# Residual group norm and per-image dynamic 3x3 convolution with projections

A Trainium2 kernel in raw Bass, and a series of changes to it. Each change is traced through the code, then its result is given.

The kernel handles 32 images in a software pipeline, in which step `i` convolves image `i`, makes `f` of image `i + 1`, takes and projects the statistics of image `i + 2` and writes out image `i - 1`. The sync engine loads `X` into four slots and stores `RES`. The scalar engine makes means, squares and evacuations, Pool builds the dynamic weights as fp16 high and low parts and the low part of `f`, the vector engine makes maxima, norms, the low parts of `Y` and results, and the tensor engine runs all matmuls through fixed PSUM banks. `S` stacks the high part of `f` on lanes 0 to 63 and the low part on lanes 64 to 127, in two parity slots. Order between engines comes from counting semaphores, and in the pipeline their awaited values grow with the image index.

## The reference

~~~python
import numpy as np
import jax
import jax.numpy as jnp
def _softmax(x, axis=-1):
    return jax.nn.softmax(x, axis=axis)
def _gelu(x):
    return jax.nn.gelu(x, approximate=True)
def _silu(x):
    return jax.nn.silu(x)
def _sigmoid(x):
    return jax.nn.sigmoid(x)
def _layernorm(x, axis=-1, eps=1e-05):
    m = jnp.mean(x, axis=axis, keepdims=True)
    v = jnp.var(x, axis=axis, keepdims=True)
    return (x - m) / jnp.sqrt(v + eps)
def _scatter_add(tgt, idx, src, axis=0):
    return tgt.at[idx].add(src)
def _segment_sum(src, seg, n):
    return jax.ops.segment_sum(src, seg, n)
kernel_name = 'mk_conv_preact_d1_conv_nchw512_r2_c320a2'
def setup_inputs(seed: int=0):
    np.random.seed(seed)
    _w = jnp.asarray
    def _rec_inputs():
        import jax
        import jax.numpy as jnp
        _gk = jax.random.key(seed)
        x = -9.26e-05 + 0.9999 * jax.random.normal(jax.random.fold_in(_gk, 1), (32, 256, 48, 48), jnp.float32)
        return x
    x = _rec_inputs()
    def _L0_conv_setup():
        import jax, jax.numpy as jnp
        import numpy as np
        K = 3
        M = 4
        key = jax.random.key(seed)
        ks = jax.random.split(key, 10)
        N, C, H, W = (32, 256, 48, 48)
        Cm = C // M
        P = 256
        sc = 0.05
        x = jax.random.normal(ks[0], (N, C, H, W), jnp.float32)
        Wc = jax.random.normal(ks[1], (Cm, C), jnp.float32) * sc
        bc = jax.random.normal(ks[2], (Cm,), jnp.float32) * sc
        Wkk = jax.random.normal(ks[3], (K * K,), jnp.float32) * sc
        bkk = jax.random.normal(ks[4], (K * K,), jnp.float32) * sc
        Wck = jax.random.normal(ks[5], (Cm, 2), jnp.float32) * sc
        bck = jax.random.normal(ks[6], (Cm,), jnp.float32) * sc
        b_ad = jax.random.normal(ks[7], (Cm,), jnp.float32) * sc
        Wf = jax.random.normal(ks[8], (P, Cm), jnp.float32) * sc
        bf = jax.random.normal(ks[9], (P,), jnp.float32) * sc
        return {'x': x, 'Wc': Wc, 'bc': bc, 'Wkk': Wkk, 'bkk': bkk, 'Wck': Wck, 'bck': bck, 'b_ad': b_ad, 'Wf': Wf, 'bf': bf}
    _L0_conv_all = _L0_conv_setup()
    _L0_conv_in = {k: v for k, v in _L0_conv_all.items() if k in ('Wc', 'bc', 'Wkk', 'bkk', 'Wck', 'bck', 'b_ad', 'Wf', 'bf')}
    del _L0_conv_all
    return {'x': x, 'L0_conv_Wc': _L0_conv_in['Wc'], 'L0_conv_bc': _L0_conv_in['bc'], 'L0_conv_Wkk': _L0_conv_in['Wkk'], 'L0_conv_bkk': _L0_conv_in['bkk'], 'L0_conv_Wck': _L0_conv_in['Wck'], 'L0_conv_bck': _L0_conv_in['bck'], 'L0_conv_b_ad': _L0_conv_in['b_ad'], 'L0_conv_Wf': _L0_conv_in['Wf'], 'L0_conv_bf': _L0_conv_in['bf']}
def reference(x, L0_conv_Wc, L0_conv_bc, L0_conv_Wkk, L0_conv_bkk, L0_conv_Wck, L0_conv_bck, L0_conv_b_ad, L0_conv_Wf, L0_conv_bf):
    import jax
    import jax.numpy as jnp
    def _L0_conv_ref(x, Wc, bc, Wkk, bkk, Wck, bck, b_ad, Wf, bf):
        import jax, jax.numpy as jnp
        import numpy as np
        K = 3
        M = 4
        N, C, H, W = x.shape
        Cm = Wc.shape[0]
        k = K
        pad = (k - 1) // 2
        f = jax.nn.relu(jnp.einsum('oc,nchw->nohw', Wc, x) + bc[None, :, None, None])
        gk1 = jax.nn.relu(jnp.mean(x, axis=(2, 3)) @ Wc.T + bc)
        g_kern = (gk1[:, :, None] * Wkk[None, None, :] + bkk[None, None, :]).reshape(N, Cm, k, k)
        xm = x.reshape(N, C, k, H // k, k, W // k).max(axis=(3, 5))
        sk = jax.nn.relu(jnp.einsum('oc,nckl->nokl', Wc, xm) + bc[None, :, None, None])
        gs = jnp.stack([g_kern, sk], axis=2)
        dynW = jax.nn.relu(jnp.einsum('oj,ncjkl->nockl', Wck, gs) + bck[None, :, None, None, None])
        def conv_one(fn, wn):
            return jax.lax.conv_general_dilated(fn[None], wn, window_strides=(1, 1), padding=[(pad, pad), (pad, pad)])[0]
        y = jax.vmap(conv_one)(f, dynW) + b_ad[None, :, None, None]
        out = jnp.einsum('oc,nchw->nohw', Wf, y) + bf[None, :, None, None]
        return out
    def _gn(v, G=32, eps=1e-05):
        B_, C_, H_, W_ = v.shape
        g = v.reshape(B_, G, C_ // G, H_, W_)
        m = jnp.mean(g, axis=(2, 3, 4), keepdims=True)
        s = jnp.var(g, axis=(2, 3, 4), keepdims=True)
        return ((g - m) / jnp.sqrt(s + eps)).reshape(v.shape)
    def _ln_c(v, eps=1e-06):
        m = jnp.mean(v, axis=1, keepdims=True)
        s = jnp.var(v, axis=1, keepdims=True)
        return (v - m) / jnp.sqrt(s + eps)
    def _ln_t(v, eps=1e-05):
        m = jnp.mean(v, axis=-1, keepdims=True)
        s = jnp.var(v, axis=-1, keepdims=True)
        return (v - m) / jnp.sqrt(s + eps)
    def _to_tokens(v):
        B_, C_, H_, W_ = v.shape
        return v.reshape(B_, C_, H_ * W_).transpose(0, 2, 1)
    def _from_tokens(t, like):
        B_, C_, H_, W_ = like.shape
        return t.transpose(0, 2, 1).reshape(B_, C_, H_, W_)
    x = x + _L0_conv_ref(_gn(x), L0_conv_Wc, L0_conv_bc, L0_conv_Wkk, L0_conv_bkk, L0_conv_Wck, L0_conv_bck, L0_conv_b_ad, L0_conv_Wf, L0_conv_bf)
    return x
_drawn_inputs = setup_inputs
def setup_inputs(seed=0):
    import zlib
    import numpy as np
    out = dict(_drawn_inputs(seed))
    spreads = {}
    factors = {'L0_conv_bc': 4.168,
     'L0_conv_Wkk': 64.0,
     'L0_conv_bkk': 8.0,
     'L0_conv_b_ad': 8.0,
     'L0_conv_bf': 4.329}
    for name, (base, spread) in spreads.items():
        noise = np.random.default_rng([zlib.crc32(name.encode()), seed]).standard_normal(out[name].shape)
        drawn = base * np.exp(spread * noise) if base else spread * noise
        out[name] = jnp.asarray(drawn.astype(out[name].dtype))
    for name, factor in factors.items():
        out[name] = (out[name] * factor).astype(out[name].dtype)
    return out
~~~

## The kernel

This version passes the check below.

~~~python
from contextlib import ExitStack
import numpy as np
import concourse.bass as bass
import concourse.mybir as mybir
from concourse.alu_op_type import AluOpType as ALU
ACT = mybir.ActivationFunctionType
F32 = mybir.dt.float32
F32R = mybir.dt.float32r
F16 = mybir.dt.float16
I32 = mybir.dt.int32
AX = mybir.AxisListType
P = 128
HALVES = 2
SIDE = 48
PIX = SIDE * SIDE
C = P * HALVES
CM = 64
K = 3
TAPS = K * K
BLOCK = SIDE // K
GROUP = 8
EPS = 1e-5
HROWS = SIDE // 2
HPIX = HROWS * SIDE
CHUNKS = 3
CROWS = HROWS // CHUNKS
CPIX = CROWS * SIDE
LEFT = 2
PITCH = LEFT + SIDE + 2
RING = 4
UNITS = 3
UPIX = PIX // UNITS
SLOTS = 3
MEAN, NEG = TAPS, TAPS + 1
FEATS = TAPS + 2
XN_BOUND = 136.0
F16_SAFE = 30000.0
EXPONENT_BITS = 0x7F800000
BANK = 512
CONV_BANKS = (0, 1)
UNIT_BANKS = (2, 4)
F_BANKS = (2, 3, 6)
STATS_BANK = 7
def wait(eng, sem, images, add=0, per=1):
    value = images * per + add
    if not isinstance(value, int) or value > 0:
        eng.wait_ge(sem, value)
def build(nc, x, wc_nat, wc_t, wf_t, bc, b_ad, bf, wkk, bkk, wck, bck, group_avg, out):
    N = x.shape[0]
    assert N % RING == 0 and N >= 3 * RING
    ctx = ExitStack()
    with ctx:
        def sb(name, shape, dt=F32):
            return ctx.enter_context(nc.sbuf_tensor(name, shape, dt))
        def sem(name):
            return ctx.enter_context(nc.semaphore(name))
        wcn = sb("wcn", [P, C])
        wct = sb("wct", [P, HALVES, P])
        wft = sb("wft", [P, HALVES, P])
        wf_hi = sb("wf_hi", [P, HALVES, P], F32R)
        wf_lo = sb("wf_lo", [P, HALVES, P], F32R)
        bcs = sb("bcs", [P, 1])
        bads = sb("bads", [P, 1])
        bfs = sb("bfs", [P, HALVES])
        out_bias = sb("out_bias", [P, HALVES])
        kk = sb("kk", [P, 2, TAPS])
        ck = sb("ck", [P, 3, CM])
        gavg = sb("gavg", [P, P])
        bnd = sb("bnd", [P, 16])
        X = sb("X", [P, RING, HALVES, PIX])
        RES = sb("RES", [P, 2, HALVES, PIX])
        unused = sb("unused", [P, 2, HALVES, PIX], mybir.dt.bfloat16)
        feats = sb("feats", [P, 2, HALVES, FEATS])
        proj_in = sb("proj_in", [P, 2, HALVES, FEATS])
        neg_mean = sb("neg_mean", [P, 2])
        sq = sb("sq", [P, 2])
        norm = sb("norm", [P, 2, 5])
        wcn_t = sb("wcn_t", [P, 2, HALVES, P])
        pool_g = sb("pool_g", [P, 2, TAPS])
        mean_act = sb("mean_act", [P, 2, TAPS + 1])
        f_bias = sb("f_bias", [P, 2])
        dyn_a = sb("dyn_a", [P, TAPS, CM])
        dyn_b = sb("dyn_b", [P, TAPS, CM])
        dyn_hi = sb("dyn_hi", [P, 2, TAPS, CM], F16)
        dyn_lo = sb("dyn_lo", [P, 2, TAPS, CM], F16)
        f32 = sb("f32", [P, 2, HROWS, SIDE])
        f_lo = sb("f_lo", [P, 2, HROWS, SIDE], F16)
        S = sb("S", [P, 2, SIDE + 2, PITCH], F16)
        Y = sb("Y", [P, 2, 2, HPIX], F32R)
        Yf = Y[:].bitcast(F32)
        ps = ctx.enter_context(nc.psum_tensor("ps", [P, 8, BANK], F32))
        pst = ps[:, STATS_BANK, :]
        const_in = sem("const_in")
        setup_dve = sem("setup_dve")
        pads_zero = sem("pads_zero")
        bound_all = sem("bound_all")
        bias_mm = sem("bias_mm")
        weights_ready = sem("weights_ready")
        loaded = [[sem(f"loaded_{b}_{t}") for t in range(HALVES)] for b in range(RING)]
        stored = [[sem(f"stored_{b}_{t}") for t in range(HALVES)] for b in range(2)]
        means = sem("means")
        maxima = sem("maxima")
        gmean_mm = sem("gmean_mm")
        neg_ready = sem("neg_ready")
        squares = sem("squares")
        gvar_mm = sem("gvar_mm")
        var_ready = sem("var_ready")
        std_ready = sem("std_ready")
        norm_step = sem("norm_step")
        wcn_ready = sem("wcn_ready")
        proj_mm = sem("proj_mm")
        relu_ready = sem("relu_ready")
        fbias_ready = sem("fbias_ready")
        gains_ready = sem("gains_ready")
        dyn_step = sem("dyn_step")
        dyn_ready = sem("dyn_ready")
        f_mm = sem("f_mm")
        f_evac = sem("f_evac")
        flo_ready = sem("flo_ready")
        f_moved = sem("f_moved")
        f_stacked = sem("f_stacked")
        conv_mm = sem("conv_mm")
        y_hi = sem("y_hi")
        y_lo = sem("y_lo")
        out_mm = sem("out_mm")
        result = sem("result")
        xd = x.rearrange("n (p t) f -> n p t f", t=HALVES)
        od = out.rearrange("n (p t) f -> n p t f", t=HALVES)
        DYN_STEPS, NORM_STEPS, OUT_UNITS = 5, 2, HALVES * UNITS
        CONSTS = 15
        def over_images(eng, step):
            for i in range(-2, RING):
                step(i, i % RING)
            with eng.Fori(1, N // RING - 1) as body:
                for u in range(RING):
                    step(body * RING + u, u)
            for i in range(N - RING, N + 1):
                step(i, i % RING)
        def inside(i):
            return not isinstance(i, int) or 0 <= i < N
        def wait_loaded(eng, i, u, t):
            b = (u + 2) % RING
            if isinstance(i, int):
                eng.wait_ge(loaded[b][t], 16 * ((i + 2) // RING + 1))
            else:
                eng.wait_ge(loaded[b][t], i * 4 + (4 * (2 - b) + 16))
        block = ctx.enter_context(nc.Block())
        @block.sync
        def _(sp):
            for lo in (0, CM):
                sp.dma_start(wcn[lo:lo + CM, :], wc_nat).then_inc(const_in, 16)
                sp.dma_start(wct[:, :, lo:lo + CM], wc_t).then_inc(const_in, 16)
                sp.dma_start(wft[lo:lo + CM, :, :], wf_t).then_inc(const_in, 16)
                sp.dma_start(bcs[lo:lo + CM, :], bc).then_inc(const_in, 16)
                sp.dma_start(bads[lo:lo + CM, :], b_ad).then_inc(const_in, 16)
            sp.dma_start(kk[:, 0, :], wkk).then_inc(const_in, 16)
            sp.dma_start(kk[:, 1, :], bkk).then_inc(const_in, 16)
            sp.dma_start(ck[:, 0:2, :], wck).then_inc(const_in, 16)
            sp.dma_start(ck[:, 2, :], bck).then_inc(const_in, 16)
            sp.dma_start(bfs[:], bf).then_inc(const_in, 16)
            for t in range(HALVES):
                sp.dma_start(X[:, 0, t, :], xd[0, :, t, :]).then_inc(loaded[0][t], 16)
            def step(i, u):
                prev, new = i - 1, i + 3
                for t in range(HALVES):
                    if inside(prev):
                        wait(sp, result, prev, UNITS * (t + 1), OUT_UNITS)
                    if inside(new):
                        sp.dma_start(X[:, (u - 1) % RING, t, :], xd[new, :, t, :]) \
                            .then_inc(loaded[(u - 1) % RING][t], 16)
                    if inside(prev):
                        sp.dma_start(od[prev, :, t, :], RES[:, (u - 1) % 2, t, :]) \
                            .then_inc(stored[(u - 1) % 2][t], 16)
            over_images(sp, step)
            for b in range(2):
                for t in range(HALVES):
                    sp.wait_ge(stored[b][t], 16 * (N // 2))
        @block.gpsimd
        def _(pool):
            nc.gpsimd.memset(feats[:], 0.0).then_inc(pads_zero, 1)
            nc.gpsimd.memset(S[:], 0.0).then_inc(pads_zero, 1)
            pool.wait_ge(setup_dve, 3)
            nc.gpsimd.partition_all_reduce(bnd[:, 2:3], bnd[:, 1:2], P, bass.bass_isa.ReduceOp.max) \
                .then_inc(bound_all, 1)
            pool.wait_ge(weights_ready, 1)
            def step(i, u):
                j, par = i + 1, (u + 1) % 2
                if not inside(j):
                    return
                wait(pool, gains_ready, j, 1)
                wait(pool, dyn_ready, j, 0, 2)
                w0 = ck[:, 0:1, :].to_broadcast([P, TAPS, CM])
                w1 = ck[:, 1:2, :].to_broadcast([P, TAPS, CM])
                b0 = ck[:, 2:3, :].to_broadcast([P, TAPS, CM])
                g = pool_g[:, par, :].unsqueeze(2).to_broadcast([P, TAPS, CM])
                s = mean_act[:, par, 0:TAPS].unsqueeze(2).to_broadcast([P, TAPS, CM])
                nc.gpsimd.tensor_tensor(dyn_a[:], w0, g, ALU.mult).then_inc(dyn_step, 1)
                nc.gpsimd.tensor_tensor(dyn_b[:], w1, s, ALU.mult).then_inc(dyn_step, 1)
                wait(pool, dyn_step, j, 2, DYN_STEPS)
                nc.gpsimd.tensor_tensor(dyn_a[:], dyn_a[:], dyn_b[:], ALU.add).then_inc(dyn_step, 1)
                wait(pool, dyn_step, j, 3, DYN_STEPS)
                nc.gpsimd.tensor_tensor(dyn_a[:], dyn_a[:], b0, ALU.add).then_inc(dyn_step, 1)
                wait(pool, dyn_step, j, 4, DYN_STEPS)
                wait(pool, f_evac, j, CHUNKS, CHUNKS)
                nc.gpsimd.tensor_tensor(f_lo[:, par], f32[:, par],
                                        S[:, par, 1:1 + HROWS, LEFT:LEFT + SIDE], ALU.subtract) \
                    .then_inc(flo_ready, 1)
                nc.gpsimd.tensor_scalar(dyn_b[:], dyn_a[:], 0.0, None, ALU.max).then_inc(dyn_step, 1)
                nc.gpsimd.tensor_scalar(dyn_hi[:, par], dyn_a[:], 0.0, None, ALU.max).then_inc(dyn_ready, 1)
                wait(pool, dyn_step, j, 5, DYN_STEPS)
                wait(pool, dyn_ready, j, 1, 2)
                nc.gpsimd.tensor_tensor(dyn_lo[:, par], dyn_b[:], dyn_hi[:, par], ALU.subtract) \
                    .then_inc(dyn_ready, 1)
            over_images(pool, step)
        @block.scalar
        def _(act):
            act.dma_start(gavg[:], group_avg).then_inc(const_in, 16)
            act.wait_ge(pads_zero, 2)
            def step(i, u):
                j, par = i + 1, (u + 1) % 2
                if inside(j):
                    wait(act, fbias_ready, j, 1)
                    for c in range(CHUNKS):
                        rows = slice(CROWS * c, CROWS * (c + 1))
                        src = ps[:, F_BANKS[c], 0:CPIX].rearrange("p (r w) -> p r w", w=SIDE)
                        wait(act, f_mm, j, c + 1, CHUNKS)
                        nc.scalar.activation(S[:, par, 1 + CROWS * c:1 + CROWS * (c + 1), LEFT:LEFT + SIDE],
                                             src, ACT.Relu, bias=f_bias[:, par:par + 1])
                        nc.scalar.activation(f32[:, par, rows, :], src, ACT.Relu,
                                             bias=f_bias[:, par:par + 1]).then_inc(f_evac, 1)
                s, sb_, spar = i + 2, (u + 2) % RING, u % 2
                if inside(s):
                    for t in range(HALVES):
                        wait_loaded(act, i, u, t)
                        nc.scalar.activation(unused[:, 0, t], X[:, sb_, t, :], ACT.Identity,
                                             scale=1.0 / PIX, accum_out=feats[:, spar, t, MEAN:MEAN + 1]) \
                            .then_inc(means, 1)
                def y_high(c):
                    wait(act, conv_mm, i, c + 1, CHUNKS)
                    for h in range(2):
                        lanes = slice(CM * h, CM * (h + 1))
                        nc.scalar.activation(Y[lanes, u % 2, h, CPIX * c:CPIX * (c + 1)],
                                             ps[lanes, CONV_BANKS[(CHUNKS * u + c) % 2], 0:CPIX],
                                             ACT.Copy).then_inc(y_hi, 1)
                if inside(i):
                    y_high(0)
                if inside(s):
                    wait(act, neg_ready, s, 1)
                    nc.scalar.activation(unused[:, 1].rearrange("p t f -> p (t f)"), X[:, sb_].rearrange("p t f -> p (t f)"), ACT.Square,
                                         bias=neg_mean[:, spar:spar + 1],
                                         accum_out=sq[:, spar:spar + 1]).then_inc(squares, 1)
                if inside(i):
                    y_high(1)
                if inside(s):
                    wait(act, var_ready, s, 1)
                    nc.scalar.activation(norm[:, spar, 1:2], norm[:, spar, 0:1], ACT.Sqrt) \
                        .then_inc(std_ready, 1)
                if inside(i):
                    y_high(2)
            over_images(act, step)
        @block.vector
        def _(dve):
            done = [0]
            def link(ins):
                done[0] += 1
                ins.then_inc(setup_dve, 1)
                dve.wait_ge(setup_dve, done[0])
            def pow2_below(col):
                c = bnd[:, col:col + 1].bitcast(I32)
                link(nc.vector.tensor_scalar(c, c, EXPONENT_BITS, None, ALU.bitwise_and))
            dve.wait_ge(const_in, 16 * (CONSTS + 1))
            dve.wait_ge(pads_zero, 2)
            link(nc.vector.tensor_reduce(bnd[:, 0:1], wcn[:], AX.X, ALU.add, apply_absolute_value=True))
            link(nc.vector.tensor_reduce(bnd[:, 15:16], bcs[:], AX.X, ALU.add, apply_absolute_value=True))
            link(nc.vector.scalar_tensor_tensor(out=bnd[:, 1:2], in0=bnd[:, 0:1], scalar=XN_BOUND,
                                                in1=bnd[:, 15:16], op0=ALU.mult, op1=ALU.add))
            dve.wait_ge(bound_all, 1)
            link(nc.vector.tensor_scalar(bnd[:, 3:4], bnd[:, 2:3], 1e-20, 1.0 / F16_SAFE, ALU.max, ALU.mult))
            link(nc.vector.reciprocal(bnd[:, 4:5], bnd[:, 3:4]))
            pow2_below(4)
            link(nc.vector.reciprocal(bnd[:, 5:6], bnd[:, 4:5]))
            link(nc.vector.tensor_reduce(bnd[:, 6:8], kk[:], AX.X, ALU.max, apply_absolute_value=True))
            link(nc.vector.tensor_reduce(bnd[:, 8:11], ck[:], AX.X, ALU.max, apply_absolute_value=True))
            link(nc.vector.scalar_tensor_tensor(out=bnd[:, 11:12], in0=bnd[:, 2:3], scalar=bnd[:, 6:7],
                                                in1=bnd[:, 7:8], op0=ALU.mult, op1=ALU.add))
            link(nc.vector.scalar_tensor_tensor(out=bnd[:, 11:12], in0=bnd[:, 11:12], scalar=bnd[:, 8:9],
                                                in1=bnd[:, 10:11], op0=ALU.mult, op1=ALU.add))
            link(nc.vector.scalar_tensor_tensor(out=bnd[:, 11:12], in0=bnd[:, 2:3], scalar=bnd[:, 9:10],
                                                in1=bnd[:, 11:12], op0=ALU.mult, op1=ALU.add))
            link(nc.vector.tensor_scalar(bnd[:, 11:12], bnd[:, 11:12], 1e-20, 1.0 / F16_SAFE, ALU.max, ALU.mult))
            link(nc.vector.reciprocal(bnd[:, 12:13], bnd[:, 11:12]))
            pow2_below(12)
            link(nc.vector.reciprocal(bnd[:, 13:14], bnd[:, 12:13]))
            dve.wait_ge(bias_mm, 1)
            link(nc.vector.tensor_tensor(out_bias[:], pst[:, 0:HALVES], bfs[:], ALU.add))
            link(nc.vector.tensor_scalar(wft[:], wft[:], bnd[:, 5:6], bnd[:, 13:14], ALU.mult, ALU.mult))
            link(nc.vector.tensor_copy(wf_hi[:], wft[:]))
            link(nc.vector.tensor_tensor(wf_lo[:], wft[:], wf_hi[:].bitcast(F32), ALU.subtract))
            link(nc.vector.tensor_scalar(wct[:], wct[:], bnd[:, 4:5], None, ALU.mult))
            link(nc.vector.tensor_scalar(bcs[:], bcs[:], bnd[:, 4:5], None, ALU.mult))
            link(nc.vector.tensor_scalar(kk[:, 0, :], kk[:, 0, :], bnd[:, 5:6], None, ALU.mult))
            link(nc.vector.tensor_scalar(ck[:], ck[:], bnd[:, 12:13], None, ALU.mult))
            link(nc.vector.tensor_scalar(ck[:, 1, :], ck[:, 1, :], bnd[:, 5:6], None, ALU.mult))
            nc.vector.memset(bnd[:, 14:15], 1.0).then_inc(weights_ready, 1)
            def y_low(i, u, c):
                for h in range(2):
                    src, dst = slice(CM * h, CM * (h + 1)), slice(CM * (1 - h), CM * (2 - h))
                    wait(dve, y_hi, i, 2 * c + h + 1, 2 * CHUNKS)
                    ins = nc.vector.tensor_tensor(Y[dst, u % 2, h, CPIX * c:CPIX * (c + 1)],
                                                  ps[src, CONV_BANKS[(CHUNKS * u + c) % 2], 0:CPIX],
                                                  Yf[src, u % 2, h, CPIX * c:CPIX * (c + 1)], ALU.subtract)
                ins.then_inc(y_lo, 1)
            def unit(j, u, k):
                t, part = divmod(k, UNITS)
                bank = UNIT_BANKS[k % 2]
                span = slice(UPIX * part, UPIX * (part + 1))
                if part == 0 and not (isinstance(j, int) and j < 2):
                    if isinstance(j, int):
                        dve.wait_ge(stored[u % 2][t], 16 * (j // 2))
                    else:
                        dve.wait_ge(stored[u % 2][t], j * 8 - 8 * (u % 2))
                wait(dve, out_mm, j, k + 1, OUT_UNITS)
                nc.vector.scalar_tensor_tensor(
                    out=RES[:, u % 2, t, span].rearrange("p (b f) -> p b f", b=2),
                    in0=ps[:, bank:bank + 2, 0:UPIX // 2], scalar=out_bias[:, t:t + 1],
                    in1=X[:, u, t, span].rearrange("p (b f) -> p b f", b=2),
                    op0=ALU.add, op1=ALU.add).then_inc(result, 1)
            def step(i, u):
                j, par, s, spar, sb_ = i + 1, (u + 1) % 2, i + 2, u % 2, (u + 2) % RING
                prev, pu = i - 1, (u - 1) % RING
                if inside(prev):
                    y_low(prev, pu, 2)
                if inside(s):
                    for t in range(HALVES):
                        wait_loaded(dve, i, u, t)
                        blocks = X[:, sb_, t, :].rearrange("p (k h l w) -> p k l h w", k=K, h=BLOCK, l=K)
                        nc.vector.tensor_reduce(
                            feats[:, spar, t, 0:TAPS].rearrange("p (k l) -> p k l", k=K),
                            blocks, AX.XY, ALU.max).then_inc(maxima, 1)
                if inside(prev):
                    unit(prev, pu, 0)
                if inside(j):
                    top, bottom = slice(1, 1 + HROWS), slice(1 + HROWS, 1 + SIDE)
                    cols = slice(LEFT, LEFT + SIDE)
                    wait(dve, flo_ready, j, 1)
                    nc.vector.tensor_copy(S[0:CM, par, bottom, cols], S[CM:P, par, top, cols]) \
                        .then_inc(f_moved, 1)
                    nc.vector.tensor_copy(S[CM:P, par, bottom, cols], f_lo[CM:P, par])
                    wait(dve, f_moved, j, 1)
                    nc.vector.tensor_copy(S[CM:P, par, top, cols], f_lo[0:CM, par]).then_inc(f_stacked, 1)
                if inside(s):
                    wait(dve, gmean_mm, s, 1)
                    nc.vector.tensor_scalar(neg_mean[:, spar:spar + 1], pst[:, 0:1], -1.0, None, ALU.mult) \
                        .then_inc(neg_ready, 1)
                if inside(prev):
                    unit(prev, pu, 1)
                if inside(i):
                    y_low(i, u, 0)
                if inside(prev):
                    unit(prev, pu, 2)
                if inside(prev):
                    unit(prev, pu, 3)
                if inside(i):
                    y_low(i, u, 1)
                if inside(prev):
                    unit(prev, pu, 4)
                    unit(prev, pu, 5)
                if inside(s):
                    var, std, r0, e, half = (norm[:, spar, q:q + 1] for q in range(5))
                    wait(dve, gvar_mm, s, 1)
                    nc.vector.tensor_scalar(var, pst[:, 1:2], 1.0 / PIX, EPS, ALU.mult, ALU.add) \
                        .then_inc(var_ready, 1)
                    wait(dve, neg_ready, s, 1)
                    wait(dve, maxima, s, HALVES, HALVES)
                    wait(dve, means, s, HALVES, HALVES)
                    nc.vector.tensor_scalar(proj_in[:, spar], feats[:, spar], neg_mean[:, spar:spar + 1],
                                            None, ALU.add)
                    wait(dve, std_ready, s, 1)
                    nc.vector.reciprocal(r0, std).then_inc(norm_step, 1)
                    wait(dve, norm_step, s, 1, NORM_STEPS + 1)
                    nc.vector.scalar_tensor_tensor(out=e, in0=r0, scalar=var, in1=r0,
                                                   op0=ALU.mult, op1=ALU.mult).then_inc(norm_step, 1)
                    wait(dve, norm_step, s, 2, NORM_STEPS + 1)
                    nc.vector.tensor_scalar(half, e, -0.5, 1.5, ALU.mult, ALU.add).then_inc(norm_step, 1)
                    wait(dve, norm_step, s, 3, NORM_STEPS + 1)
                    nc.vector.tensor_scalar(wcn_t[:, spar], wct[:], r0, half, ALU.mult, ALU.mult) \
                        .then_inc(wcn_ready, 1)
                if inside(s):
                    wait(dve, proj_mm, s, 1)
                    nc.vector.tensor_scalar(mean_act[:, spar], pst[:, 4:4 + TAPS + 1], bcs[:], 0.0,
                                            ALU.add, ALU.max).then_inc(relu_ready, 1)
                    nc.vector.tensor_scalar(f_bias[:, spar:spar + 1], pst[:, 4 + NEG:5 + NEG], bcs[:], None,
                                            ALU.add).then_inc(fbias_ready, 1)
                    wait(dve, relu_ready, s, 1)
                    nc.vector.scalar_tensor_tensor(out=pool_g[:, spar, :], in0=kk[:, 0, :],
                                                   scalar=mean_act[:, spar, MEAN:MEAN + 1],
                                                   in1=kk[:, 1, :], op0=ALU.mult, op1=ALU.add) \
                        .then_inc(gains_ready, 1)
            over_images(dve, step)
        @block.tensor
        def _(pe):
            pe.wait_ge(const_in, 16 * (CONSTS + 1))
            for t in range(HALVES):
                mm = nc.tensor.matmul(pst[:, t:t + 1], wft[0:CM, t, :], bads[0:CM, :], start=True, stop=True)
            mm.then_inc(bias_mm, 1)
            pe.wait_ge(weights_ready, 1)
            def step(i, u):
                j, s, spar = i + 1, i + 2, u % 2
                prev, pu = i - 1, (u - 1) % RING
                if inside(j):
                    wait(pe, wcn_ready, j, 1)
                    for c in range(CHUNKS):
                        if c < 2:
                            if inside(i - 2):
                                wait(pe, result, i - 2, 5, OUT_UNITS)
                        else:
                            wait(pe, f_evac, i, CHUNKS, CHUNKS)
                        for t in range(HALVES):
                            for h in range(2):
                                at = HPIX * h + CPIX * c
                                mm = nc.tensor.matmul(ps[CM * h:CM * (h + 1), F_BANKS[c], 0:CPIX],
                                                      wcn_t[:, (u + 1) % 2, t, 0:CM],
                                                      X[:, (u + 1) % RING, t, at:at + CPIX],
                                                      start=(t == 0), stop=(t == HALVES - 1))
                        mm.then_inc(f_mm, 1)
                def unit(k):
                    if not inside(prev):
                        return
                    t, part = divmod(k, UNITS)
                    if k == 0:
                        wait(pe, y_lo, prev, CHUNKS, CHUNKS)
                        if inside(j):
                            wait(pe, f_evac, j, 2, CHUNKS)
                    wait(pe, result, prev, k - 1, OUT_UNITS)
                    for q in range(2):
                        at = UPIX * part + CPIX * q
                        src = Y[:, pu % 2, at // HPIX, at % HPIX:at % HPIX + CPIX]
                        for w in (wf_hi, wf_lo):
                            mm = nc.tensor.matmul(ps[:, UNIT_BANKS[k % 2] + q, 0:CPIX], w[:, t, :], src,
                                                  start=(w is wf_hi), stop=(w is wf_lo))
                    mm.then_inc(out_mm, 1)
                def conv(slot):
                    if not inside(i):
                        return
                    c, part = divmod(slot, SLOTS)
                    if part == 0:
                        if c == 0:
                            wait(pe, f_stacked, i, 1)
                            wait(pe, dyn_ready, i, 2, 2)
                        wait(pe, y_lo, i, c - 1, CHUNKS)
                    passes = [(w, tap) for w in (dyn_hi, dyn_lo) for tap in range(TAPS)]
                    some = len(passes) // SLOTS
                    for n in range(some * part, some * (part + 1)):
                        w, tap = passes[n]
                        dy, dx = divmod(tap, K)
                        for h in range(2):
                            r = HROWS * h + CROWS * c + dy
                            mm = nc.tensor.matmul(
                                ps[CM * h:CM * (h + 1), CONV_BANKS[(CHUNKS * u + c) % 2], 0:CPIX],
                                w[:, u % 2, tap, :],
                                S[:, u % 2, r:r + CROWS, LEFT - 1 + dx:LEFT - 1 + dx + SIDE],
                                start=(n == 0), stop=(n == len(passes) - 1))
                    if part == SLOTS - 1:
                        mm.then_inc(conv_mm, 1)
                def group_mean():
                    if inside(s):
                        wait(pe, means, s, HALVES, HALVES)
                        wait(pe, gains_ready, j, 1)
                        for t in range(HALVES):
                            mm = nc.tensor.matmul(pst[:, 0:1], gavg[:], feats[:, spar, t, MEAN:MEAN + 1],
                                                  start=(t == 0), stop=(t == HALVES - 1))
                        mm.then_inc(gmean_mm, 1)
                def group_var():
                    if inside(s):
                        wait(pe, squares, s, 1)
                        nc.tensor.matmul(pst[:, 1:2], gavg[:], sq[:, spar:spar + 1], start=True, stop=True) \
                            .then_inc(gvar_mm, 1)
                def project():
                    if inside(s):
                        wait(pe, wcn_ready, s, 1)
                        for t in range(HALVES):
                            mm = nc.tensor.matmul(pst[:, 4:4 + FEATS], wcn_t[:, spar, t, :],
                                                  proj_in[:, spar, t, :],
                                                  start=(t == 0), stop=(t == HALVES - 1))
                        mm.then_inc(proj_mm, 1)
                conv(0)
                conv(1)
                unit(0)
                conv(2)
                unit(1)
                group_mean()
                conv(3)
                unit(2)
                conv(4)
                unit(3)
                conv(5)
                unit(4)
                conv(6)
                unit(5)
                group_var()
                conv(7)
                conv(8)
                project()
            over_images(pe, step)
def kernel(x, L0_conv_Wc, L0_conv_bc, L0_conv_Wkk, L0_conv_bkk, L0_conv_Wck, L0_conv_bck,
           L0_conv_b_ad, L0_conv_Wf, L0_conv_bf):
    import concourse.bacc as bacc
    from concourse.bass_utils import run_bass_kernel_spmd
    x = np.asarray(x)
    n = x.shape[0]
    rows = lambda a, *shape: np.ascontiguousarray(np.broadcast_to(np.asarray(a), (P, *shape)))
    arrays = {
        "x": x.reshape(n, C, PIX),
        "wc_nat": np.asarray(L0_conv_Wc),
        "wc_t": np.ascontiguousarray(np.asarray(L0_conv_Wc).T).reshape(P, HALVES, CM),
        "wf_t": np.ascontiguousarray(np.asarray(L0_conv_Wf).reshape(P, HALVES, CM).transpose(2, 1, 0)),
        "bc": np.asarray(L0_conv_bc).reshape(CM, 1),
        "b_ad": np.asarray(L0_conv_b_ad).reshape(CM, 1),
        "bf": np.asarray(L0_conv_bf).reshape(P, HALVES),
        "wkk": rows(L0_conv_Wkk, TAPS),
        "bkk": rows(L0_conv_bkk, TAPS),
        "wck": rows(np.asarray(L0_conv_Wck).T, 2, CM),
        "bck": rows(L0_conv_bck, CM),
        "group_avg": np.kron(np.eye(P * HALVES // GROUP), np.full((GROUP // HALVES,) * 2, 1.0 / GROUP))
        .astype(np.float32),
    }
    nc = bacc.Bacc("TRN2", target_bir_lowering=False, num_devices=1)
    args = [nc.dram_tensor(k, a.shape, mybir.dt.from_np(a.dtype), kind="ExternalInput").ap()
            for k, a in arrays.items()]
    out = nc.dram_tensor("out", (n, C, PIX), F32, kind="ExternalOutput").ap()
    build(nc, *args, out)
    r = run_bass_kernel_spmd(nc, [arrays], core_ids=[0])
    return r.results[0]["out"].reshape(x.shape)
~~~

## The check

Each version is built for the chip and then run in the instruction-level simulator with its race detector on. The run must end, and the outputs must be finite and agree with the reference within bounds. A version can fail by a data race (a PSUM bank conflict among them), a semaphore race, a deadlock, NaN or inf, wrong values, a read of memory that it has not written, or a refusal by the build. The simulator fills memory that was never written with NaN and refuses most reads of bytes that still belong to an earlier tile.

## Change 1, to the kernel above

~~~diff
--- before.py
+++ after.py
@@ -76,7 +76,7 @@
         sq = sb("sq", [P, 2])
         norm = sb("norm", [P, 2, 5])
         wcn_t = sb("wcn_t", [P, 2, HALVES, P])
-        pool_g = sb("pool_g", [P, 2, TAPS])
+        pool_g = sb("pool_g", [P, 2, 2, TAPS])
         mean_act = sb("mean_act", [P, 2, TAPS + 1])
         f_bias = sb("f_bias", [P, 2])
         dyn_a = sb("dyn_a", [P, TAPS, CM])
@@ -192,24 +192,26 @@
                 w0 = ck[:, 0:1, :].to_broadcast([P, TAPS, CM])
                 w1 = ck[:, 1:2, :].to_broadcast([P, TAPS, CM])
                 b0 = ck[:, 2:3, :].to_broadcast([P, TAPS, CM])
-                g = pool_g[:, par, :].unsqueeze(2).to_broadcast([P, TAPS, CM])
+                g = pool_g[:, par, 0, :].unsqueeze(2).to_broadcast([P, TAPS, CM])
                 s = mean_act[:, par, 0:TAPS].unsqueeze(2).to_broadcast([P, TAPS, CM])
                 nc.gpsimd.tensor_tensor(dyn_a[:], w0, g, ALU.mult).then_inc(dyn_step, 1)
                 nc.gpsimd.tensor_tensor(dyn_b[:], w1, s, ALU.mult).then_inc(dyn_step, 1)
                 wait(pool, dyn_step, j, 2, DYN_STEPS)
                 nc.gpsimd.tensor_tensor(dyn_a[:], dyn_a[:], dyn_b[:], ALU.add).then_inc(dyn_step, 1)
-                wait(pool, dyn_step, j, 3, DYN_STEPS)
-                nc.gpsimd.tensor_tensor(dyn_a[:], dyn_a[:], b0, ALU.add).then_inc(dyn_step, 1)
-                wait(pool, dyn_step, j, 4, DYN_STEPS)
                 wait(pool, f_evac, j, CHUNKS, CHUNKS)
                 nc.gpsimd.tensor_tensor(f_lo[:, par], f32[:, par],
                                         S[:, par, 1:1 + HROWS, LEFT:LEFT + SIDE], ALU.subtract) \
                     .then_inc(flo_ready, 1)
-                nc.gpsimd.tensor_scalar(dyn_b[:], dyn_a[:], 0.0, None, ALU.max).then_inc(dyn_step, 1)
-                nc.gpsimd.tensor_scalar(dyn_hi[:, par], dyn_a[:], 0.0, None, ALU.max).then_inc(dyn_ready, 1)
+                wait(pool, dyn_step, j, 3, DYN_STEPS)
+                nc.gpsimd.tensor_tensor(dyn_a[:], dyn_a[:], b0, ALU.add).then_inc(dyn_step, 1)
+                wait(pool, dyn_step, j, 4, DYN_STEPS)
+                pool.wait_ge(weights_ready, 1)
+                nc.gpsimd.tensor_scalar(dyn_a[:], dyn_a[:], 0.0, None, ALU.max).then_inc(dyn_step, 1)
                 wait(pool, dyn_step, j, 5, DYN_STEPS)
+                pool.wait_ge(weights_ready, 1)
+                nc.gpsimd.tensor_copy(dyn_hi[:, par], dyn_a[:]).then_inc(dyn_ready, 1)
                 wait(pool, dyn_ready, j, 1, 2)
-                nc.gpsimd.tensor_tensor(dyn_lo[:, par], dyn_b[:], dyn_hi[:, par], ALU.subtract) \
+                nc.gpsimd.tensor_tensor(dyn_lo[:, par], dyn_a[:], dyn_hi[:, par], ALU.subtract) \
                     .then_inc(dyn_ready, 1)
             over_images(pool, step)
         @block.scalar
@@ -392,7 +394,7 @@
                     nc.vector.tensor_scalar(f_bias[:, spar:spar + 1], pst[:, 4 + NEG:5 + NEG], bcs[:], None,
                                             ALU.add).then_inc(fbias_ready, 1)
                     wait(dve, relu_ready, s, 1)
-                    nc.vector.scalar_tensor_tensor(out=pool_g[:, spar, :], in0=kk[:, 0, :],
+                    nc.vector.scalar_tensor_tensor(out=pool_g[:, spar, 0, :], in0=kk[:, 0, :],
                                                    scalar=mean_act[:, spar, MEAN:MEAN + 1],
                                                    in1=kk[:, 1, :], op0=ALU.mult, op1=ALU.add) \
                         .then_inc(gains_ready, 1)
~~~

The change gives `pool_g` an extra axis of which index 0 is used, moves the `f_lo` subtraction ahead of the `b0` add, rectifies `dyn_a` in place, copies it to `dyn_hi`, and repeats waits on `weights_ready`. Two things are to be checked: whether `dyn_step` still rises by `DYN_STEPS` per image with each wait covering its producer, and whether `dyn_a` stays unmodified until `dyn_lo` has been computed from it.

In the Pool step for image j, five instructions carry `.then_inc(dyn_step, 1)`: two multiplies, the add of `dyn_b`, the add of `b0` and the in-place `ALU.max`. That equals `DYN_STEPS` = 5. The waits stand at 5j+2 before the first add, 5j+3 before the `b0` add, 5j+4 before the max and 5j+5 before the copy, each one covering the last write of what is read next. The Trainium skill (GPSIMD Engine Reference) says that a Pool instruction's completion gates what waits on its semaphore, and every reuse here has that wait. `weights_ready` has been 1 since before the loop, so its repeated waits pass.

After the max, only the copy and the `dyn_lo` subtraction touch `dyn_a`, both as readers. The subtraction awaits `dyn_ready` at 2j+1, so `dyn_hi` is complete. The next write of `dyn_a` is the following image's first multiply, behind a wait for 2j+2, which includes `dyn_lo`. `pool_g` is written and read at index 0 of one parity, and the `f_lo` subtraction keeps its `f_evac` wait.

Verdict: it passes the check.

Result: the version passed the check.

## Change 2, on top of change 1

~~~diff
--- before.py
+++ after.py
@@ -198,6 +198,9 @@
                 nc.gpsimd.tensor_tensor(dyn_b[:], w1, s, ALU.mult).then_inc(dyn_step, 1)
                 wait(pool, dyn_step, j, 2, DYN_STEPS)
                 nc.gpsimd.tensor_tensor(dyn_a[:], dyn_a[:], dyn_b[:], ALU.add).then_inc(dyn_step, 1)
+                wait(pool, dyn_step, j, 3, DYN_STEPS)
+                nc.gpsimd.tensor_tensor(dyn_a[:], dyn_a[:], b0, ALU.add).then_inc(dyn_step, 1)
+                wait(pool, dyn_step, j, 4, DYN_STEPS)
                 wait(pool, f_evac, j, CHUNKS, CHUNKS)
                 nc.gpsimd.tensor_tensor(f_lo[:, par], f32[:, par],
                                         S[:, par, 1:1 + HROWS, LEFT:LEFT + SIDE], ALU.subtract) \
~~~

The change inserts an add of `b0` into `dyn_a`, with a `dyn_step` increment and two waits, before the `f_lo` subtraction, and leaves the later add in place. Two things are to be checked: whether `dyn_a` holds the bias `b0` exactly once when it is rectified, and whether the `dyn_step` increments per image equal the `DYN_STEPS` that every wait multiplies by.

With the inserted lines `dyn_a` receives the first product, the sum with `dyn_b`, then `b0`, and after the `f_lo` subtraction `b0` again from the line left in place. The bias enters twice before the max, so the dynamic weights are wrong.

The increments of `dyn_step` are now two multiplies, the sum, two adds of `b0` and the max: six per image, while every wait multiplies by `DYN_STEPS` = 5. In image 0 the inserted add gives count 4 and the second `b0` add gives count 5. The max awaits 4, which was already awaited before the `f_lo` subtraction. `pool.wait_ge(weights_ready, 1)` was met in setup and orders nothing. On Pool, completion does not hold back the next instruction without a wait or an explicit drain that covers it, so the max reads `dyn_a` unordered against the second add's write.

This race is met in the first image, before the doubled bias can reach an output. Each Pool core rereads only its own partitions here, so the missing wait breaks the check's rule; the doubled bias would also be wrong on a chip.

Verdict: it fails with a data race.

Result: the version failed with a data race.

~~~text
RaceCondition: Single-core race (core 0)
READ(dyn_a) without proper synchronization with prior op WRITE(dyn_a) which is Pool instruction #15, but this READ is only synchronized with Pool instructions through #13.
Prior Instruction I-272 :  PL TensorTensor wait:S[dyn_step]>=3 out=[dt.float32@dyn_a_set:[[576, 128], [1, 576]]] in=[dt.float32@dyn_a_set:[[576, 128], [1, 576]], dt.float32@ck_set+128:[[192, 128], [0, 9], [1, 64]]] op=AluOpType.add  update:S[dyn_step]++1
[cut]
~~~

## Change 3, to the kernel above

~~~diff
--- before.py
+++ after.py
@@ -86,6 +86,7 @@
         f32 = sb("f32", [P, 2, HROWS, SIDE])
         f_lo = sb("f_lo", [P, 2, HROWS, SIDE], F16)
         S = sb("S", [P, 2, SIDE + 2, PITCH], F16)
+        Q = sb("Q", [P, 2, SIDE, PITCH], F16)
         Y = sb("Y", [P, 2, 2, HPIX], F32R)
         Yf = Y[:].bitcast(F32)
         ps = ctx.enter_context(nc.psum_tensor("ps", [P, 8, BANK], F32))
@@ -114,11 +115,13 @@
         gains_ready = sem("gains_ready")
         dyn_step = sem("dyn_step")
         dyn_ready = sem("dyn_ready")
+        dyn_paired = sem("dyn_paired")
         f_mm = sem("f_mm")
         f_evac = sem("f_evac")
         flo_ready = sem("flo_ready")
         f_moved = sem("f_moved")
         f_stacked = sem("f_stacked")
+        q_upper = sem("q_upper")
         conv_mm = sem("conv_mm")
         y_hi = sem("y_hi")
         y_lo = sem("y_lo")
@@ -179,6 +182,7 @@
         def _(pool):
             nc.gpsimd.memset(feats[:], 0.0).then_inc(pads_zero, 1)
             nc.gpsimd.memset(S[:], 0.0).then_inc(pads_zero, 1)
+            nc.gpsimd.memset(Q[:], 0.0).then_inc(pads_zero, 1)
             pool.wait_ge(setup_dve, 3)
             nc.gpsimd.partition_all_reduce(bnd[:, 2:3], bnd[:, 1:2], P, bass.bass_isa.ReduceOp.max) \
                 .then_inc(bound_all, 1)
@@ -215,7 +219,7 @@
         @block.scalar
         def _(act):
             act.dma_start(gavg[:], group_avg).then_inc(const_in, 16)
-            act.wait_ge(pads_zero, 2)
+            act.wait_ge(pads_zero, 3)
             def step(i, u):
                 j, par = i + 1, (u + 1) % 2
                 if inside(j):
@@ -235,6 +239,11 @@
                         nc.scalar.activation(unused[:, 0, t], X[:, sb_, t, :], ACT.Identity,
                                              scale=1.0 / PIX, accum_out=feats[:, spar, t, MEAN:MEAN + 1]) \
                             .then_inc(means, 1)
+                if inside(j):
+                    wait(act, f_moved, j, 1)
+                    nc.scalar.activation(Q[CM:P, par, :, LEFT:LEFT + SIDE],
+                                         S[0:CM, par, 1:1 + SIDE, LEFT:LEFT + SIDE], ACT.Copy) \
+                        .then_inc(q_upper, 1)
                 def y_high(c):
                     wait(act, conv_mm, i, c + 1, CHUNKS)
                     for h in range(2):
@@ -269,7 +278,7 @@
                 c = bnd[:, col:col + 1].bitcast(I32)
                 link(nc.vector.tensor_scalar(c, c, EXPONENT_BITS, None, ALU.bitwise_and))
             dve.wait_ge(const_in, 16 * (CONSTS + 1))
-            dve.wait_ge(pads_zero, 2)
+            dve.wait_ge(pads_zero, 3)
             link(nc.vector.tensor_reduce(bnd[:, 0:1], wcn[:], AX.X, ALU.add, apply_absolute_value=True))
             link(nc.vector.tensor_reduce(bnd[:, 15:16], bcs[:], AX.X, ALU.add, apply_absolute_value=True))
             link(nc.vector.scalar_tensor_tensor(out=bnd[:, 1:2], in0=bnd[:, 0:1], scalar=XN_BOUND,
@@ -330,6 +339,10 @@
                 prev, pu = i - 1, (u - 1) % RING
                 if inside(prev):
                     y_low(prev, pu, 2)
+                if inside(i):
+                    wait(dve, dyn_ready, i, 2, 2)
+                    nc.vector.tensor_copy(dyn_lo[CM:P, u % 2, 0:K], dyn_lo[CM:P, u % 2, K:2 * K]) \
+                        .then_inc(dyn_paired, 1)
                 if inside(s):
                     for t in range(HALVES):
                         wait_loaded(dve, i, u, t)
@@ -337,16 +350,19 @@
                         nc.vector.tensor_reduce(
                             feats[:, spar, t, 0:TAPS].rearrange("p (k l) -> p k l", k=K),
                             blocks, AX.XY, ALU.max).then_inc(maxima, 1)
+                top, bottom = slice(1, 1 + HROWS), slice(1 + HROWS, 1 + SIDE)
+                cols = slice(LEFT, LEFT + SIDE)
+                if inside(j):
+                    wait(dve, f_evac, j, CHUNKS, CHUNKS)
+                    nc.vector.tensor_copy(S[0:CM, par, bottom, cols], S[CM:P, par, top, cols]) \
+                        .then_inc(f_moved, 1)
+                    wait(dve, f_moved, j, 1)
+                    nc.vector.tensor_copy(Q[0:CM, par, 1:SIDE, :], S[0:CM, par, 1:SIDE, :])
                 if inside(prev):
                     unit(prev, pu, 0)
                 if inside(j):
-                    top, bottom = slice(1, 1 + HROWS), slice(1 + HROWS, 1 + SIDE)
-                    cols = slice(LEFT, LEFT + SIDE)
                     wait(dve, flo_ready, j, 1)
-                    nc.vector.tensor_copy(S[0:CM, par, bottom, cols], S[CM:P, par, top, cols]) \
-                        .then_inc(f_moved, 1)
                     nc.vector.tensor_copy(S[CM:P, par, bottom, cols], f_lo[CM:P, par])
-                    wait(dve, f_moved, j, 1)
                     nc.vector.tensor_copy(S[CM:P, par, top, cols], f_lo[0:CM, par]).then_inc(f_stacked, 1)
                 if inside(s):
                     wait(dve, gmean_mm, s, 1)
@@ -446,19 +462,20 @@
                     if part == 0:
                         if c == 0:
                             wait(pe, f_stacked, i, 1)
-                            wait(pe, dyn_ready, i, 2, 2)
+                            wait(pe, q_upper, i, 1)
+                            wait(pe, dyn_paired, i, 1)
                         wait(pe, y_lo, i, c - 1, CHUNKS)
-                    passes = [(w, tap) for w in (dyn_hi, dyn_lo) for tap in range(TAPS)]
+                    passes = [(dyn_hi[:, u % 2, tap, :], S, *divmod(tap, K)) for tap in range(TAPS)]
+                    passes += [(dyn_lo[:, u % 2, dx, :], Q, 0, dx) for dx in range(K)]
+                    passes += [(dyn_lo[:, u % 2, 2 * K + dx, :], S, 2, dx) for dx in range(K)]
                     some = len(passes) // SLOTS
                     for n in range(some * part, some * (part + 1)):
-                        w, tap = passes[n]
-                        dy, dx = divmod(tap, K)
+                        w, src, dy, dx = passes[n]
                         for h in range(2):
                             r = HROWS * h + CROWS * c + dy
                             mm = nc.tensor.matmul(
                                 ps[CM * h:CM * (h + 1), CONV_BANKS[(CHUNKS * u + c) % 2], 0:CPIX],
-                                w[:, u % 2, tap, :],
-                                S[:, u % 2, r:r + CROWS, LEFT - 1 + dx:LEFT - 1 + dx + SIDE],
+                                w, src[:, u % 2, r:r + CROWS, LEFT - 1 + dx:LEFT - 1 + dx + SIDE],
                                 start=(n == 0), stop=(n == len(passes) - 1))
                     if part == SLOTS - 1:
                         mm.then_inc(conv_mm, 1)
~~~

The change adds a buffer `Q` holding the high part of `f` at two row offsets, copies three taps of `dyn_lo` into its upper lanes, and cuts the convolution to fifteen passes. Two things are to be checked: whether `Q` and the paired `dyn_lo` give each tap its right row, and whether the new waits on `f_evac`, `f_moved`, `q_upper` and `dyn_paired` order every access without a cycle.

`dyn_lo` taps 0 to 2 belong to dy 0, 3 to 5 to dy 1, 6 to 8 to dy 2. `Q[0:CM]` row r holds `S[0:CM]` row r, with row 0 zero from the memset; `Q[CM:P]` row r holds `S[0:CM]` row r+1. The pairing copy puts taps 3 to 5 over 0 to 2 on the upper lanes, so a `Q` pass yields dy 0 and dy 1 together, and `S` yields dy 2. Rows reach 24+16+7 = 47, inside `Q`. Fifteen passes fill three slots of five; only low times low, about 2^-22, is dropped for six taps.

`pads_zero` gets three increments. `f_evac` at 3j+3 leads to `f_moved`, then to both `Q` copies. `conv` awaits `q_upper`, `dyn_paired`, and `f_stacked`, which sits behind the lower copy on the vector queue. By the Trainium skill (PSUM — Partial Sum Buffer) that queue is strict FIFO and matmuls complete in program order, so `f_mm` of j follows image j-2's reads of the slot. Pool rewrites a `dyn_lo` slot only behind `gains_ready`, which follows `proj_mm` and thus the convolution that awaited `dyn_paired`. `f_evac` of j needs only vector steps up to j-2 and `dyn_ready` of i likewise, so no wait closes a cycle.

Verdict: it passes the check.

Result: the version passed the check.

## Change 4, on top of change 3

~~~diff
--- before.py
+++ after.py
@@ -339,10 +339,6 @@
                 prev, pu = i - 1, (u - 1) % RING
                 if inside(prev):
                     y_low(prev, pu, 2)
-                if inside(i):
-                    wait(dve, dyn_ready, i, 2, 2)
-                    nc.vector.tensor_copy(dyn_lo[CM:P, u % 2, 0:K], dyn_lo[CM:P, u % 2, K:2 * K]) \
-                        .then_inc(dyn_paired, 1)
                 if inside(s):
                     for t in range(HALVES):
                         wait_loaded(dve, i, u, t)
~~~

The change removes the vector engine's copy of `dyn_lo` taps `K:2 * K` into taps `0:K` on the upper lanes, along with its wait and increment. Two things are to be checked: whether `dyn_paired` still reaches the value that `conv` awaits, and whether the upper lanes of `dyn_lo` hold the weights that match the rows in `Q[CM:P]`.

In the version it starts from, the removed `tensor_copy` carries the only `.then_inc(dyn_paired, 1)`. `conv` keeps `wait(pe, dyn_paired, i, 1)`, which asks for 1 at image 0. The semaphore stays at 0, so the tensor engine parks in step 0, in `conv(0)`, before the first convolution matmul.

`group_mean()` for image 2 comes later in that same step, so `gmean_mm` stays at 2. The vector engine in step 0 passes `f_moved` and `flo_ready` and then awaits `gmean_mm` at 3. It therefore never raises `gains_ready` to 3, which Pool awaits for image 2. The scalar engine reaches `y_high(0)` and awaits `conv_mm` at 1, which only the parked `conv` could raise. The sync engine awaits `result`. Nothing that still runs increments `dyn_paired`.

A second fault lies behind this wait. The upper lanes of `dyn_lo` taps 0 to 2 keep their dy 0 weights, while `Q[CM:P]` holds rows shifted for dy 1, so the low weights of dy 1 would never be applied. No matmul reaches that data, because the wait stands in front of it.

Verdict: it deadlocks.

Result: the version deadlocked.

~~~text
DeadlockException: Deadlock detected!
simulate(): machine quiescent with 55 timeline(s) still parked — deadlock:
  core 0 I-1099: parked on SemWait { wait: SyncWait { sync_type: semaphore, id: 120, ant_name: Some("gmean_mm"), wait_mode: sem_ge_imm, wait_value: Some(3), wait_reg: None }, receive_overhead_ns: 7 }
  core 0 I-1101: parked on DeviceAcquire { device: Engine { engine: DVE, component: WAIT_STAGE }, role: OTHER, parts: DeviceParts { mask: 65535, mode: 0 } }
  core 0 I-1103: parked on DeviceAcquire { device: Engine { engine: DVE, component: WAIT_STAGE }, role: OTHER, parts: DeviceParts { mask: 65535, mode: 0 } }
  core 0 I-1105: parked on DeviceAcquire { device: Engine { engine: DVE, component: WAIT_STAGE }, role: OTHER, parts: DeviceParts { mask: 65535, mode: 0 } }
[cut]
~~~

## Change 5, to the kernel above

~~~diff
--- before.py
+++ after.py
@@ -439,18 +439,16 @@
                             mm = nc.tensor.matmul(ps[:, UNIT_BANKS[k % 2] + q, 0:CPIX], w[:, t, :], src,
                                                   start=(w is wf_hi), stop=(w is wf_lo))
                     mm.then_inc(out_mm, 1)
-                def conv(slot):
+                def conv(c, part):
                     if not inside(i):
                         return
-                    c, part = divmod(slot, SLOTS)
                     if part == 0:
                         if c == 0:
                             wait(pe, f_stacked, i, 1)
                             wait(pe, dyn_ready, i, 2, 2)
                         wait(pe, y_lo, i, c - 1, CHUNKS)
                     passes = [(w, tap) for w in (dyn_hi, dyn_lo) for tap in range(TAPS)]
-                    some = len(passes) // SLOTS
-                    for n in range(some * part, some * (part + 1)):
+                    for n in range(TAPS * part, TAPS * (part + 1)):
                         w, tap = passes[n]
                         dy, dx = divmod(tap, K)
                         for h in range(2):
@@ -460,47 +458,37 @@
                                 w[:, u % 2, tap, :],
                                 S[:, u % 2, r:r + CROWS, LEFT - 1 + dx:LEFT - 1 + dx + SIDE],
                                 start=(n == 0), stop=(n == len(passes) - 1))
-                    if part == SLOTS - 1:
+                    if part == 1:
                         mm.then_inc(conv_mm, 1)
-                def group_mean():
-                    if inside(s):
-                        wait(pe, means, s, HALVES, HALVES)
-                        wait(pe, gains_ready, j, 1)
-                        for t in range(HALVES):
-                            mm = nc.tensor.matmul(pst[:, 0:1], gavg[:], feats[:, spar, t, MEAN:MEAN + 1],
-                                                  start=(t == 0), stop=(t == HALVES - 1))
-                        mm.then_inc(gmean_mm, 1)
-                def group_var():
-                    if inside(s):
-                        wait(pe, squares, s, 1)
-                        nc.tensor.matmul(pst[:, 1:2], gavg[:], sq[:, spar:spar + 1], start=True, stop=True) \
-                            .then_inc(gvar_mm, 1)
-                def project():
-                    if inside(s):
-                        wait(pe, wcn_ready, s, 1)
-                        for t in range(HALVES):
-                            mm = nc.tensor.matmul(pst[:, 4:4 + FEATS], wcn_t[:, spar, t, :],
-                                                  proj_in[:, spar, t, :],
-                                                  start=(t == 0), stop=(t == HALVES - 1))
-                        mm.then_inc(proj_mm, 1)
-                conv(0)
-                conv(1)
+                conv(0, 0)
                 unit(0)
-                conv(2)
+                conv(0, 1)
+                if inside(s):
+                    wait(pe, means, s, HALVES, HALVES)
+                    wait(pe, gains_ready, j, 1)
+                    for t in range(HALVES):
+                        mm = nc.tensor.matmul(pst[:, 0:1], gavg[:], feats[:, spar, t, MEAN:MEAN + 1],
+                                              start=(t == 0), stop=(t == HALVES - 1))
+                    mm.then_inc(gmean_mm, 1)
                 unit(1)
-                group_mean()
-                conv(3)
+                conv(1, 0)
                 unit(2)
-                conv(4)
+                conv(1, 1)
                 unit(3)
-                conv(5)
+                conv(2, 0)
+                if inside(s):
+                    wait(pe, squares, s, 1)
+                    nc.tensor.matmul(pst[:, 1:2], gavg[:], sq[:, spar:spar + 1], start=True, stop=True) \
+                        .then_inc(gvar_mm, 1)
                 unit(4)
-                conv(6)
+                conv(2, 1)
+                if inside(s):
+                    wait(pe, wcn_ready, s, 1)
+                    for t in range(HALVES):
+                        mm = nc.tensor.matmul(pst[:, 4:4 + FEATS], wcn_t[:, spar, t, :], proj_in[:, spar, t, :],
+                                              start=(t == 0), stop=(t == HALVES - 1))
+                    mm.then_inc(proj_mm, 1)
                 unit(5)
-                group_var()
-                conv(7)
-                conv(8)
-                project()
             over_images(pe, step)
 def kernel(x, L0_conv_Wc, L0_conv_bc, L0_conv_Wkk, L0_conv_bkk, L0_conv_Wck, L0_conv_bck,
            L0_conv_b_ad, L0_conv_Wf, L0_conv_bf):
~~~

The change splits each convolution chunk into two parts instead of three, inlines the statistics matmuls, and reorders them among the `conv` and `unit` calls, placing `unit(5)` last. Two things are to be checked: whether both parts together cover every pass before `conv_mm` is incremented, and whether the vector engine can signal `wcn_ready` for image `s` before the tensor engine issues `unit(5)`.

`passes` has 18 entries, two weights times nine taps. Part 0 issues n = 0 to 8 and part 1 issues n = 9 to 17, so `start` falls on n = 0 and `stop` on n = 17, and `conv_mm` is raised only when `part == 1`. Each chunk is therefore complete when it is signalled, and this place holds.

The vector step runs `unit(prev, pu, 4)` and `unit(prev, pu, 5)` before the block that computes `var`, raises `var_ready` and ends in `wcn_ready`. Its `unit(prev, pu, 5)` awaits `out_mm` at 6·prev+6. The tensor engine now awaits `wcn_ready` at s+1 and projects before it issues `unit(5)`, which gives that sixth increment.

Step 1 is the first with both `prev` = 0 and `s` = 3. The vector engine awaits `out_mm` at 6 while the tensor engine has given five. The tensor engine awaits `wcn_ready` at 4 while the vector engine has given three, for images 0 to 2. Each holds the increment that the other needs. The scalar engine then stands at `var_ready` 4 and Pool at `gains_ready` 4.

Verdict: it deadlocks.

Result: the version deadlocked.

~~~text
DeadlockException: Deadlock detected!
simulate(): machine quiescent with 26 timeline(s) still parked — deadlock:
  core 0 I-1132: parked on SemWait { wait: SyncWait { sync_type: semaphore, id: 142, ant_name: Some("out_mm"), wait_mode: sem_ge_imm, wait_value: Some(6), wait_reg: None }, receive_overhead_ns: 7 }
  core 0 I-1134: parked on DeviceAcquire { device: Engine { engine: DVE, component: WAIT_STAGE }, role: OTHER, parts: DeviceParts { mask: 65535, mode: 0 } }
  core 0 I-1137: parked on DeviceAcquire { device: Engine { engine: DVE, component: WAIT_STAGE }, role: OTHER, parts: DeviceParts { mask: 65535, mode: 0 } }
  core 0 I-2167: parked on DeviceAcquire { device: Engine { engine: PE, component: WAIT_STAGE }, role: OTHER, parts: DeviceParts { mask: 65535, mode: 0 } }
[cut]
~~~

## Change 6, to the kernel above

~~~diff
--- before.py
+++ after.py
@@ -198,18 +198,18 @@
                 nc.gpsimd.tensor_tensor(dyn_b[:], w1, s, ALU.mult).then_inc(dyn_step, 1)
                 wait(pool, dyn_step, j, 2, DYN_STEPS)
                 nc.gpsimd.tensor_tensor(dyn_a[:], dyn_a[:], dyn_b[:], ALU.add).then_inc(dyn_step, 1)
-                wait(pool, dyn_step, j, 3, DYN_STEPS)
-                nc.gpsimd.tensor_tensor(dyn_a[:], dyn_a[:], b0, ALU.add).then_inc(dyn_step, 1)
-                wait(pool, dyn_step, j, 4, DYN_STEPS)
                 wait(pool, f_evac, j, CHUNKS, CHUNKS)
                 nc.gpsimd.tensor_tensor(f_lo[:, par], f32[:, par],
                                         S[:, par, 1:1 + HROWS, LEFT:LEFT + SIDE], ALU.subtract) \
                     .then_inc(flo_ready, 1)
-                nc.gpsimd.tensor_scalar(dyn_b[:], dyn_a[:], 0.0, None, ALU.max).then_inc(dyn_step, 1)
-                nc.gpsimd.tensor_scalar(dyn_hi[:, par], dyn_a[:], 0.0, None, ALU.max).then_inc(dyn_ready, 1)
+                wait(pool, dyn_step, j, 3, DYN_STEPS)
+                nc.gpsimd.tensor_tensor(dyn_a[:], dyn_a[:], b0, ALU.add).then_inc(dyn_step, 1)
+                wait(pool, dyn_step, j, 4, DYN_STEPS)
+                nc.gpsimd.tensor_scalar(dyn_a[:], dyn_a[:], 0.0, None, ALU.max).then_inc(dyn_step, 1)
                 wait(pool, dyn_step, j, 5, DYN_STEPS)
+                nc.gpsimd.tensor_copy(dyn_hi[:, par], dyn_a[:]).then_inc(dyn_ready, 1)
                 wait(pool, dyn_ready, j, 1, 2)
-                nc.gpsimd.tensor_tensor(dyn_lo[:, par], dyn_b[:], dyn_hi[:, par], ALU.subtract) \
+                nc.gpsimd.tensor_tensor(dyn_lo[:, par], dyn_a[:], dyn_hi[:, par], ALU.subtract) \
                     .then_inc(dyn_ready, 1)
             over_images(pool, step)
         @block.scalar
~~~

The change moves the `f_lo` subtraction ahead of the `b0` add, rectifies `dyn_a` in place instead of into `dyn_b`, and makes `dyn_hi` a copy of `dyn_a`. Two things are to be checked: whether each read of `dyn_a` follows its latest write through `dyn_step` with `DYN_STEPS` increments per image, and whether the write to `dyn_hi` still follows the convolution's last read of that slot.

Per image `dyn_step` rises at the two multiplies, the sum, the `b0` add and the in-place max, which is 5 = `DYN_STEPS`. `dyn_a` is read by the sum behind 5j+2, by the `b0` add behind 5j+3, by the max behind 5j+4 and by the copy behind 5j+5, so each read names its latest write. The `dyn_lo` subtraction reads it after `dyn_ready` 2j+1, with no write between. The next image's first multiply waits until `dyn_ready` is 2j+2, which includes that subtraction. The `f_lo` subtraction touches neither `dyn_a` nor `dyn_b` and follows its own `f_evac` wait.

Slot `par` of `dyn_hi` was last read by the convolution of image j-2, in tensor step j-2. `project()` for image j comes after `conv(8)` in that step. The Trainium skill (TensorE: Matmul & The Clock Gate) states that matmuls complete in program order, so `proj_mm` at j+1 means that the convolution has ended. The vector engine awaits `proj_mm` before it raises `relu_ready` and then `gains_ready`, and Pool awaits `gains_ready` at j+1 ahead of all its writes for image j. The copy into `dyn_hi` therefore follows the last read.

Verdict: it passes the check.

Result: the version passed the check.
